# A change to a kernel

A Trainium2 kernel in raw Bass. Each change is traced through the code before it is run; then its result is given, and at the end why.

## The inputs

From the reference program:

~~~python
kernel_name = 'mk_macaron_d1_jaxref_r8_f149ac'
_drawn_inputs = setup_inputs
def setup_inputs(seed: int=0):
    np.random.seed(seed)
    _w = jnp.asarray
    def _L0_attn_setup():
        import jax, jax.numpy as jnp
        import numpy as np
        H = 512
        D = H // 4
        key = jax.random.key(seed)
        k1, k2, k3, k4, k5 = jax.random.split(key, 5)
        x = jax.random.normal(k1, (4, 512, H), dtype=jnp.float32)
        s_in = 1.0 / np.sqrt(H)
        Wqkv = jax.random.normal(k2, (H, 3 * D), dtype=jnp.float32) * s_in
        bqkv = jax.random.normal(k3, (3 * D,), dtype=jnp.float32) * 0.01
        Wo = jax.random.normal(k4, (D, H), dtype=jnp.float32) * (1.0 / np.sqrt(D))
        bo = jax.random.normal(k5, (H,), dtype=jnp.float32) * 0.01
        return {'x': x, 'Wqkv': Wqkv, 'bqkv': bqkv, 'Wo': Wo, 'bo': bo}
    _L0_attn_in = _L0_attn_setup()
    def _L0_ffn_setup():
        import jax, jax.numpy as jnp
        import numpy as np
        TOP_K = 2
        key = jax.random.key(seed)
        k0, k1, k2 = jax.random.split(key, 3)
        B, S, D, H, E = (4, 256, 512, 512, 8)
        sc = 1.0 / np.sqrt(D).astype(np.float32)
        x = jax.random.normal(k0, (B, S, D), dtype=jnp.float32)
        W_gate = jax.random.normal(k1, (D, E), dtype=jnp.float32) * sc
        b_gate = jnp.zeros((E,), dtype=jnp.float32)
        W_e = jax.random.normal(k2, (E, D, H), dtype=jnp.float32) * sc
        b_e = jnp.zeros((E, H), dtype=jnp.float32)
        return {'x': x, 'W_gate': W_gate, 'b_gate': b_gate, 'W_e': W_e, 'b_e': b_e}
    _L0_ffn_in = _L0_ffn_setup()
    _d = {'L0_attn_x': _L0_attn_in['x'], 'L0_attn_Wqkv': _L0_attn_in['Wqkv'], 'L0_attn_bqkv': _L0_attn_in['bqkv'], 'L0_attn_Wo': _L0_attn_in['Wo'], 'L0_attn_bo': _L0_attn_in['bo'], 'L0_ffn_W_gate': _L0_ffn_in['W_gate'], 'L0_ffn_b_gate': _L0_ffn_in['b_gate'], 'L0_ffn_W_e': _L0_ffn_in['W_e'], 'L0_ffn_b_e': _L0_ffn_in['b_e']}
    _x0 = _d['L0_attn_x']
    _d['L0_attn_x'] = jax.random.normal(jax.random.fold_in(jax.random.key(seed), 1), (4, 256, 512), dtype=_x0.dtype)
    del _x0
    return _d
def setup_inputs(seed=0):
    import zlib
    import numpy as np
    out = dict(_drawn_inputs(seed))
    spreads = {'L0_ffn_b_gate': (0.0, 0.1), 'L0_ffn_b_e': (0.0, 0.1)}
    factors = {'L0_attn_bqkv': 2.964, 'L0_attn_bo': 4.171}
    for name, (base, spread) in spreads.items():
        noise = np.random.default_rng([zlib.crc32(name.encode()), seed]).standard_normal(out[name].shape)
        drawn = base * np.exp(spread * noise) if base else spread * noise
        out[name] = jnp.asarray(drawn.astype(out[name].dtype))
    for name, factor in factors.items():
        out[name] = (out[name] * factor).astype(out[name].dtype)
    return out
~~~

## The kernel

This version passes the check below. Parts that the changes do not touch are left out, as marked.

~~~python
from contextlib import ExitStack
import concourse.bass as bass
from concourse import mybir
P = 128
ALU = mybir.AluOpType
ACT = mybir.ActivationFunctionType
F32 = mybir.dt.float32
F32R = mybir.dt.float32r
BF16 = mybir.dt.bfloat16
I32 = mybir.dt.int32
U32 = mybir.dt.uint32
AX_X = mybir.AxisListType.X
EPS = 1e-5
TOP_K = 2
def macaron_kernel(nc, x_in, w_qkv, b_qkv, w_o, b_o, w_gate, b_gate, w_e, b_e, out):
    B, S, H = x_in.shape
    E, _, HO = w_e.shape
    D = w_o.shape[0]
    T = B * S
    NT = T // P
    NC = H // P
    TB = S // P
    J = NT * TOP_K
    JB = TB * TOP_K
    NS = T * TOP_K // P + E - 1
    WE = NC * H
# ... lines 27 to 32 stand in the diff
    out_rows = out.rearrange("b s h -> (b s) h")
    with ExitStack() as ctx:
        def sb(name, shape, dt=F32, at=ctx):
            return at.enter_context(nc.sbuf_tensor(name, shape, dt))
        def psum(name, shape):
            return ctx.enter_context(nc.psum_tensor(name, shape, F32))
        def sem(name):
            return ctx.enter_context(nc.semaphore(name))
        xn_dram = [nc.dram_tensor(f"xn_dram{f}", [T, H], F32, kind="Internal") for f in range(2)]
        z_dram = [nc.dram_tensor(f"z_dram{f}", [TOP_K * T, H], F32, kind="Internal") for f in range(2)]
        XN = 4
        XG = 3
        YB = 3
        ZB = 2
        MR = 8
        x = sb("x", [P, NT, H])
        whi = sb("whi", [P, E * WE], F32R)
        with ExitStack() as loading:
            raw = sb("raw", [P, E * WE], at=loading)
# ... lines 52 to 58 stand in the diff
        wg = sb("wg", [P, NC, E])
        bg = sb("bg", [E, 1])
        bv_bc = sb("bv_bc", [P, D])
# ... lines 62 to 64 left out
        var_eps = sb("var_eps", [P, MR])
        rstd = sb("rstd", [P, MR])
        neg_half = sb("neg_half", [P, TB])
# ... lines 68 to 73 stand in the diff
        ones = sb("ones", [P, P], BF16)
        iota_e = sb("iota_e", [P, E])
        iota_r = sb("iota_r", [P, P], BF16)
        iota_t = sb("iota_t", [P, NS])
        thresh = sb("thresh", [P, E, NT])
# ... lines 79 to 103 stand in the diff
        pinv = sb("pinv", [P, TB])
        with ExitStack() as shared:
            xn = sb("xn", [P, XN, H], at=shared)
# ... lines 107 to 119 stand in the diff
                v_ring = [sb(f"v{i}", [P, TB, D], at=part) for i in range(2)]
                prob = sb("prob", [P, TB, S], at=part)
                pt = sb("pt", [P, TB, S], at=part)
                ot = prob[:, 0, :]
                z_rows = sb("z_rows", [P, ZB, TOP_K, H], at=part)
        with ExitStack() as shared:
            xg = sb("xg", [P, XG, H], at=shared)
            xt_hi = sb("xt_hi", [P, 2, H], F32R, at=shared)
# ... lines 128 to 139 stand in the diff
        v_ps = psum("v_ps", [P, 512])
        sp_ps = psum("sp_ps", [P, 512])
        g_ps = psum("g_ps", [P, 512])
        rk_ps = psum("rk_ps", [P, 512])
        y_ps = [y0_ps, qk_ps]
# ... lines 145 to 147 left out
        rank = rk_ps[:, 0:(NT + 1) * E].rearrange("p (t e) -> p t e", e=E)
        list_ps = g_ps[:, 0:2 * NS].rearrange("p (a t) -> p a t", a=2)
        PE_CONSTS = 3
        CONSTS = 12 + YB
# ... lines 152 to 157 left out
        const_made = sem("const_made")
# ... lines 159 to 169 left out
        xn_stored = [sem(f"xn_stored{s}") for s in range(NT)]
        tp_full = sem("tp_full")
# ... lines 172 to 181 left out
        row_made = sem("row_made")
        row_hot_made = sem("row_hot_made")
# ... lines 184 to 186 left out
        sent_made = sem("sent_made")
        gathered = [sem(f"gathered{s}") for s in range(XG)]
        xt_made = sem("xt_made")
        exp_done = sem("exp_done")
# ... lines 191 to 197 stand in the diff
        bo_added = sem("bo_added")
        qk_done = sem("qk_done")
        qk_copied = sem("qk_copied")
# ... lines 201 to 207 left out
        ot_done = sem("ot_done")
# ... lines 209 to 214 left out
        tp_uses = [u for b in range(B) for u in of("g0", b)] + [("exp0", t) for t in range(NS)]
        tp_uses += of("att", 0)
        norms = [u for b in range(B) for u in of("g0", b)] + of("att", 0) + of("att", 1)
        for b in range(B):
            tp_uses += (of("att", b + 1) if b + 1 < B else []) + (of("g1", b - 1) if b else [])
            norms += (of("g1", b - 1) if b else []) + (of("att", b + 2) if b + 2 < B else [])
        norms += of("g1", B - 1)
        tp_uses += of("g1", B - 1) + [("exp1", t) for t in range(NS)]
        use_no = {u: n for n, u in enumerate(tp_uses)}
        norm_no = {u: n for n, u in enumerate(norms)}
        def xn_slot(n):
            return n if n < NT else n % XN
        def xn_at(n):
            s = xn_slot(n)
            return xn[:, s, :] if s < XN else xn_more[:, s - XN, :]
        def last_in_slot(n):
# ... lines 231 to 237 stand in the diff
        WARM_ATT = 14
        AHEAD = 5
        DVE_HALVES = [1, 3, 5, 7, 12, 13, 14, 15]
# ... lines 241 to 244 left out
        def split_lo(eng, n, done):
            eng.wait_ge(hi_made, n + 1)
            eng.tensor_tensor(half(wlo, n), half(raw, n), half(whi, n).bitcast(F32),
                              ALU.subtract).then_inc(done, 1)
        HEAD, STEP = 2, 6
        LOOPS = (NS - 1 - HEAD) // STEP
        REST = HEAD + LOOPS * STEP
        def slot_uses(ring, s):
            return sum(1 for t in range(NS) if t % ring == s)
        block = ctx.enter_context(nc.Block())
        @block.sync
        def _(sp):
            for b in range(B):
                sp.dma_start(x[:, TB * b:TB * (b + 1), :],
                             x_rows[b * S:(b + 1) * S, :].rearrange("(t p) h -> p t h", p=P)
                             ).then_inc(x_in_sem[b], 16)
            for n in range(2 * E):
                if n >= AHEAD:
                    sp.wait_ge(hi_made, n - AHEAD + 1)
                rows = w_e[n // 2].rearrange("(c p) h -> p c h", p=P)
                sp.dma_start(half(raw, n).rearrange("p (c h) -> p c h", h=H),
                             rows[:, NC // 2 * (n % 2):NC // 2 * (n % 2 + 1), :]
                             ).then_inc(raw_in[n], 16)
            sp.wait_ge(gathered[XG - 1], 16)
            sp.dma_start(wqkv[:], w_qkv.rearrange("(c p) n -> p c n", p=P)).then_inc(att_in, 16)
            sp.dma_start(wo[:], w_o).then_inc(att_in, 16)
            sp.dma_start(bqk[:], b_qkv[0:2 * D].rearrange("(j d) -> d j", j=2),
# ... lines 272 to 305 stand in the diff
            for s in range(YB):
                sp.wait_ge(scattered[s], 16 * 2 * slot_uses(YB, s))
            sp.wait_ge(out_stored, 16 * NT)
        @block.gpsimd
        def _(pool):
            steps = [0]
            def link(ins):
                steps[0] += 1
                ins.then_inc(const_step, 1)
                pool.wait_ge(const_step, steps[0])
            pool.memset(ones_row[:], 1.0).then_inc(const_made, 1)
            link(pool.memset(ident[:], 0.0))
            pool.affine_select(out=ident[:], in_=ident[:], compare_op=ALU.not_equal, fill=1.0, base=0,
                               pattern=[[-1, P]], channel_multiplier=1).then_inc(const_made, 1)
            link(pool.memset(ones[:], 1.0))
            pool.affine_select(out=before[:], in_=ones[:], compare_op=ALU.is_gt, fill=0.0, base=0,
                               pattern=[[1, P]], channel_multiplier=-1).then_inc(const_made, 1)
            pool.memset(neg_half[:], -0.5).then_inc(const_made, 1)
            pool.iota(iota_e[:], pattern=[[1, E]], base=0, channel_multiplier=0,
                      allow_small_or_imprecise_dtypes=True).then_inc(const_made, 1)
            pool.iota(iota_r[:], pattern=[[1, P]], base=0, channel_multiplier=0,
                      allow_small_or_imprecise_dtypes=True).then_inc(const_made, 1)
            pool.iota(iota_t[:], pattern=[[1, NS]], base=0, channel_multiplier=0,
                      allow_small_or_imprecise_dtypes=True).then_inc(const_made, 1)
            pool.iota(thresh[:], pattern=[[0, E], [P, NT]], base=0, channel_multiplier=0,
                      allow_small_or_imprecise_dtypes=True).then_inc(const_made, 1)
            pool.iota(part_id[:], pattern=[[0, 1]], base=0, channel_multiplier=1,
                      allow_small_or_imprecise_dtypes=True).then_inc(const_made, 1)
            pool.iota(place_id[:].rearrange("p (t k) -> p t k", k=TOP_K), pattern=[[P, NT], [T, TOP_K]],
                      base=-NO_PAIR, channel_multiplier=0,
# ... lines 336 to 342 stand in the diff
            def deviations(kind, b):
                n = norm_no[(kind, TB * b)]
                s = n % MR
# ... lines 346 to 350 left out
            def gather(f, t):
                if t >= XG:
                    pool.wait_ge(tp_full, use_no[(f"exp{f}", t - XG)] + 1)
                pool.indirect_dma_start(
                    out=xg[:, t % XG, :], out_offset=None, in_=xn_dram[f][:, :],
                    in_offset=bass.IndirectOffsetOnAxis(ap=tok[:, t:t + 1], axis=0)
                ).then_inc(gathered[t % XG], 16)
            def scatter(f, t):
                pool.wait_ge(yrow_made, f * NS + t + 1)
                pool.indirect_dma_start(
                    out=z_dram[f][:, :], out_offset=bass.IndirectOffsetOnAxis(ap=place[:, t:t + 1], axis=0),
                    in_=yrow[:, t % YB, :], in_offset=None, bounds_check=TOP_K * T - 1, oob_is_err=False
                ).then_inc(scattered[t % YB], 16)
            def experts(f):
                pool.wait_ge(tok_made, f + 1)
                for s in range(NT):
                    pool.wait_ge(xn_stored[s], 16 * stores_from(s, len(norms) if f else NT))
                for t in range(XG + 1):
                    gather(f, t)
                for t in range(NS):
# ... lines 371 to 382 stand in the diff
                    pool.wait_ge(xn_made, norm_no[("att", i)] + 1)
# ... lines 384 to 390 stand in the diff
            for n in POOL_HALVES:
                split_lo(pool, n, lo_made_pool)
            experts(0)
# ... lines 394 to 396 left out
            add_bo(0)
            add_bo(1)
# ... lines 399 to 405 stand in the diff
                    deviations("att", b + 2)
# ... lines 407 to 414 stand in the diff
            act.dma_start(wg[:], w_gate.rearrange("(c p) e -> p c e", p=P)).then_inc(gate_in, 16)
            act.dma_start(bg[:], b_gate.rearrange("(e a) -> e a", a=1),
# ... lines 417 to 425 left out
            def copy_gate(f, b):
                for i in range(TB * b, TB * (b + 1)):
# ... lines 428 to 431 left out
                    act.wait_ge(tp_full, n + 1)
                    act.activation(xt_gate[:, :, (i % TB) * P:(i % TB + 1) * P],
                                   tp_ps[n % 2][:].rearrange("p (c t) -> p c t", c=NC),
                                   ACT.Copy).then_inc(tp_copied, 1)
            def copy_logits(f, b):
# ... lines 437 to 440 left out
                act.activation(logit_t[:], gate_ps, ACT.Identity, bias=bg[:]).then_inc(gate_copied, 1)
            def copy_att(b):
                for i in range(TB * b, TB * (b + 1)):
# ... lines 444 to 446 left out
                    act.wait_ge(tp_full, n + 1)
                    act.activation(xt_att[:, :, (i % TB) * P:(i % TB + 1) * P],
                                   tp_ps[n % 2][:].rearrange("p (c t) -> p c t", c=NC),
# ... lines 450 to 454 left out
            def experts(f):
                n0 = use_no[(f"exp{f}", 0)]
                def hi_rows(t, full, done):
                    act.wait_ge(tp_full, full)
                    if done is not None:
                        act.wait_ge(exp_done, done)
# ... lines 461 to 477 stand in the diff
                with act.Fori(1, LOOPS) as r:
# ... lines 479 to 485 stand in the diff
                act.wait_ge(qk_done, b + 1)
                if b:
                    act.wait_ge(score_done, b)
                for j in range(2):
                    act.activation(qk[:, j, :], qk_ps[:, j * S:(j + 1) * S], ACT.Identity,
                                   bias=bqk[:, j:j + 1]).then_inc(qk_copied, 1)
            def softmax(b):
# ... lines 493 to 496 left out
                for q in range(TB):
                    act.activation(prob[:, q, :], sp_ps[:, q * S:(q + 1) * S], ACT.Exp,
                                   bias=nmax[:, q:q + 1], scale=SCALE,
# ... lines 500 to 513 left out
            for e in BE_ACT:
                act.wait_ge(be_done, e + 1)
                act.activation(be_bc[:, e * H:(e + 1) * H], be_ps[e % len(be_ps)][:], ACT.Copy
# ... lines 517 to 521 left out
            for b in range(B):
                if b + 1 < B:
                    copy_att(b + 1)
                if b == 0:
                    for s in range(YB):
                        act.wait_ge(scattered[s], 16 * slot_uses(YB, s))
# ... lines 528 to 547 left out
        def _(pe):
            def warm_up(n, bank=rk_ps):
                for _ in range(n):
                    pe.matmul(bank[:], ones[:], ones[:].unsqueeze(1).broadcast_to([P, 4, P]),
                              start=True, stop=True)
            def broadcast_be(e):
                if e >= len(be_ps):
                    pe.wait_ge(be_copied, e - len(be_ps) + 1)
                pe.matmul(be_ps[e % len(be_ps)][:], ones_row[:], be_bc[0:1, e * H:(e + 1) * H],
                          start=True, stop=True).then_inc(be_done, 1)
            def transpose_xn(kind, b):
                for i in range(TB * b, TB * (b + 1)):
# ... lines 560 to 566 left out
                    for c in range(NC):
                        last = pe.transpose(tp_ps[n % 2][:, c * P:(c + 1) * P],
                                            xn_at(m)[:, c * P:(c + 1) * P], ident[:])
                    last.then_inc(tp_full, 1)
            exp_uses = {n: int(kind[-1]) * NS + t for n, (kind, t) in enumerate(tp_uses) if kind[:3] == "exp"}
            def gate(f, b):
# ... lines 573 to 575 left out
                for c in range(NC):
                    last = pe.matmul(gate_ps, wg[:, c, :], xt_gate[:, c, :],
                                     start=(c == 0), stop=(c == NC - 1))
# ... lines 579 to 584 left out
            def count(f, b):
# ... lines 586 to 588 left out
                elif f:
                    pe.wait_ge(rank_read, B + 1)
                for i in range(TB * b, TB * (b + 1)):
                    for k in range(TOP_K):
                        pe.matmul(rank[:, i, :], before[:], onehot[:, i, k, :],
                                  start=(i == 0 and k == 0), stop=False, skip_group_check=True)
                        rest = onehot[:, i, k, :].unsqueeze(1).broadcast_to([P, NT - i, E])
                        last = pe.matmul(rank[:, i + 1:NT + 1, :], ones[:], rest,
                                         start=False, stop=(i == NT - 1 and k == TOP_K - 1),
                                         skip_group_check=True)
                last.then_inc(rank_done, 1)
            def token_list(f):
                pe.wait_ge(mark_made, 2 * (f + 1))
                for j in range(J):
                    if j % JB == 0:
                        pe.wait_ge(row_hot_made, (f * J + j) // JB + 1)
                    last = pe.matmul(list_ps, row_hot[:, j, :], mark[:, :, j, :],
                                     start=(j == 0), stop=(j == J - 1))
                last.then_inc(list_done, 1)
                warm_up(WARM[f])
            def experts(f):
                n0 = use_no[(f"exp{f}", 0)]
                def transposes(t, landed, free_sem, free):
                    pe.wait_ge(gathered[t % XG], landed)
                    pe.wait_ge(free_sem, free)
                    for c in range(NC):
                        last = pe.transpose(tp_ps[(n0 + t) % 2][:, c * P:(c + 1) * P],
                                            xg[:, t % XG, c * P:(c + 1) * P], ident[:])
                    last.then_inc(tp_full, 1)
                def product(t, tile_no, copied, made, read):
                    e = pe.value_load(eid[0:1, bass.ds(tile_no, 1)], min_val=0, max_val=E - 1)
                    pe.wait_ge(tp_copied, copied)
# ... lines 621 to 633 stand in the diff
                    return 16 * (f * slot_uses(XG, t % XG) + t // XG + 1)
                def tile(t):
                    if t + 1 < NS:
                        if t:
# ... lines 638 to 644 stand in the diff
                    warm_up(WARM_SPLIT)
                    pe.wait_ge(lo_made_dve, len(DVE_HALVES))
# ... lines 647 to 651 left out
                with pe.Fori(0, LOOPS) as r:
                    for j in range(STEP):
                        t = HEAD + j
# ... lines 655 to 661 stand in the diff
                pe.wait_ge(tp_copied, use_no[("att", TB * (b + 1) - 1)] + 1)
# ... lines 663 to 669 stand in the diff
                    for c in range(NC):
                        last = pe.matmul(qk_ps[:, j * S:(j + 1) * S], wqkv[:, c, j * D:(j + 1) * D],
                                         xt_att[:, c, :], start=(c == 0), stop=(c == NC - 1))
                last.then_inc(qk_done, 1)
            def project_v(b):
                if b:
                    pe.wait_ge(v_made, b)
                for i in range(TB):
                    for c in range(NC):
                        last = pe.matmul(v_ps[:, i * D:(i + 1) * D], xt_att[:, c, i * P:(i + 1) * P],
                                         wqkv[:, c, 2 * D:3 * D], start=(c == 0), stop=(c == NC - 1))
# ... lines 681 to 703 left out
            def project_out(b):
# ... lines 705 to 708 left out
                for q in range(TB):
                    pe.matmul(y_ps[q][:], ot[:, q * P:(q + 1) * P], wo[:], start=True, stop=True
                              ).then_inc(wo_done, 1)
            pe.wait_ge(const_made, PE_CONSTS)
# ... lines 713 to 715 left out
            for _ in range(2):
# ... lines 717 to 733 left out
            pe.wait_ge(z_first[0][0], 16)
# ... lines 735 to 770 left out
        def _(dve):
            steps = [0]
            def step(ins):
                steps[0] += 1
                ins.then_inc(dve_step, 1)
                return steps[0]
            def link(ins):
                dve.wait_ge(dve_step, step(ins))
            def copy_be(e):
                dve.wait_ge(be_done, e + 1)
                dve.tensor_copy(be_bc[:, e * H:(e + 1) * H], be_ps[e % len(be_ps)][:]).then_inc(be_copied, 1)
            def moments(kind, b):
                n = norm_no[(kind, TB * b)]
                s = n % MR
# ... lines 785 to 791 stand in the diff
                    dve.wait_ge(dve_step, read[i])
                    last = step(dve.bn_aggr(mv[:, s + i, :], stats[:, s + i, :]))
# ... lines 794 to 796 left out
                dve.tensor_scalar(var_eps[:, s:s + TB], mv[:, s:s + TB, 1], EPS, None,
                                  ALU.add).then_inc(var_made, 1)
            def normalise(kind, b):
                for i in range(TB * b, TB * (b + 1)):
                    n = norm_no[(kind, i)]
                    s = n % MR
                    if last_in_slot(n) is not None:
                        dve.wait_ge(tp_full, use_no[norms[last_in_slot(n)]] + 1)
# ... lines 805 to 809 left out
            def choose(f, b):
                m = f * B + b
                dve.wait_ge(logit_done, m + 1)
                tops = [step(dve.max(top[:, i, :], logit_ps[:, i, :])) for i in range(TB)]
                for i in range(TB):
                    dve.wait_ge(dve_step, tops[i])
                    last = dve.max_index(topi[:, i, :], top[:, i, :], logit_ps[:, i, :])
                    if i + 1 < TB:
# ... lines 818 to 826 stand in the diff
            def pick_rank(f, b):
                tiles = slice(TB * b, TB * (b + 1))
                dve.wait_ge(rank_done, f * B + b + 1)
                dve.tensor_tensor(picked[:, tiles], onehot[:, tiles],
                                  rank[:, tiles, :].unsqueeze(2).broadcast_to([P, TB, TOP_K, E]),
                                  ALU.mult).then_inc(rank_read, 1)
            def sum_rank(b):
                tiles = slice(TB * b, TB * (b + 1))
                return dve.tensor_reduce(rank_f[:, pair_columns(b)],
                                         picked[:, tiles].rearrange("p t k e -> p (t k) e"), AX_X, ALU.add)
            def rank_to_int(b):
                return dve.tensor_copy(rank_u[:, pair_columns(b)], rank_f[:, pair_columns(b)])
# ... lines 839 to 844 left out
            def split_rank(f, b):
                pick_rank(f, b)
                dve.wait_ge(rank_read, f * (B + 1) + b + 1)
                link(sum_rank(b))
                link(rank_to_int(b))
                rank_row(b).then_inc(row_made, 1)
                step(rank_tile(b))
            def row_hots(f, b):
                dve.wait_ge(row_made, f * B + b + 1)
                dve.tensor_tensor(row_hot[:, pair_columns(b), :],
                                  iota_r[:].unsqueeze(1).broadcast_to([P, JB, P]),
                                  slot_r[:, pair_columns(b)].unsqueeze(2).broadcast_to([P, JB, P]),
                                  ALU.is_equal).then_inc(row_hot_made, 1)
            def tile_experts(f):
                link(dve.tensor_tensor(passed[:], iota_t[0:1, :].unsqueeze(2).broadcast_to([1, NS, E]),
                                       incl[0:1, :].unsqueeze(1).broadcast_to([1, NS, E]), ALU.is_ge))
# ... lines 861 to 868 stand in the diff
                    dve.tensor_scalar(sent[:], sent_f[:], 16.0, None, ALU.mult).then_inc(sent_made, 1)
                else:
                    link(dve.tensor_scalar(sent_f[:], sent_f[:], 16.0, None, ALU.mult))
                    dve.tensor_tensor(sent[:], sent_f[:], sent_all[:], ALU.add).then_inc(sent_made, 1)
            def route(f, halves_left):
                pick_rank(f, B - 1)
                dve.tensor_tensor(above[:], rank[:, NT, :].unsqueeze(2).broadcast_to([P, E, NT]),
                                  thresh[:], ALU.is_gt).then_inc(rank_read, 1)
                dve.wait_ge(rank_read, (f + 1) * (B + 1))
                rank_step = step(sum_rank(B - 1))
                tile_step = step(dve.tensor_reduce(ntile[:], above[:], AX_X, ALU.add))
                dve.wait_ge(dve_step, rank_step)
                rank_step = step(rank_to_int(B - 1))
                dve.wait_ge(dve_step, tile_step)
                tile_step = step(dve.tensor_tensor_scan(incl[:], ntile[:], zeros_e[:], 0.0, ALU.add, ALU.add))
# ... lines 884 to 886 left out
                tile_step = step(dve.tensor_tensor(excl[:], incl[:], ntile[:], ALU.subtract))
                rank_step = step(rank_tile(B - 1))
                dve.wait_ge(dve_step, tile_step)
                link(dve.tensor_tensor(picked[:], onehot[:], excl[:].unsqueeze(1).unsqueeze(1)
                                       .broadcast_to([P, NT, TOP_K, E]), ALU.mult))
                link(dve.tensor_reduce(start_t[:], picked[:].rearrange("p t k e -> p (t k) e"), AX_X, ALU.add))
                link(dve.tensor_tensor(slot_t[:], start_t[:], rank_t[:], ALU.add))
                dve.tensor_tensor(in_tile[:], iota_t[:].unsqueeze(1).broadcast_to([P, J, NS]),
                                  slot_t[:].unsqueeze(2).broadcast_to([P, J, NS]), ALU.is_equal
                                  ).then_inc(in_tile_made, 1)
                dve.wait_ge(in_tile_made, f + 1)
                dve.tensor_tensor(mark[:, 1, :, :], in_tile[:],
                                  place_id[:].unsqueeze(2).broadcast_to([P, J, NS]),
# ... lines 900 to 904 left out
                link(dve.tensor_scalar(place_lo[:], list_ps[:, 0, :], float(NO_PAIR), None, ALU.add))
                link(dve.tensor_tensor(place[:], list_ps[:, 1, :], place_lo[:], ALU.add))
                dve.tensor_single_scalar(tok[:], place[:], T - 1, ALU.bitwise_and).then_inc(tok_made, 1)
# ... lines 908 to 912 left out
            def experts(f):
                n0 = use_no[(f"exp{f}", 0)]
                def lo_rows(t, copied):
                    dve.wait_ge(tp_copied, copied)
                    dve.tensor_tensor(xt_lo[:, t % 2, :], tp_ps[(n0 + t) % 2][:],
                                      xt_hi[:, t % 2, :].bitcast(F32), ALU.subtract).then_inc(xt_made, 1)
                def bias(t, tile_no, done, used):
                    e = dve.value_load(eid[0:1, bass.ds(tile_no, 1)], min_val=0, max_val=E - 1)
                    dve.wait_ge(exp_done, done)
                    if used is not None:
                        dve.wait_ge(yrow_made, used)
                    dve.tensor_tensor(ypre[:, t % 2, :], y_ps[t % 2][:],
                                      be_bc[:, bass.ds(e * H, H)], ALU.add).then_inc(ypre_made, 1)
# ... lines 926 to 932 stand in the diff
                    tile(t)
                with dve.Fori(0, LOOPS) as r:
                    for j in range(STEP):
                        t = HEAD + j
                        lo_rows(t + 1, r * STEP + (n0 + t + 2))
# ... lines 938 to 963 stand in the diff
                if b >= 2:
                    dve.wait_ge(ot_done, b - 1)
                dve.tensor_tensor(v_ring[b % 2][:], v_ps[:, 0:TB * D].rearrange("p (t d) -> p t d", t=TB),
                                  bv_bc[:].unsqueeze(1).broadcast_to([P, TB, D]), ALU.add
# ... lines 968 to 975 left out
            for _ in range(2):
                copy_be(biases.pop(0))
            dve.wait_ge(const_made, CONSTS)
            todo = list(DVE_HALVES)
            split_lo(dve, todo.pop(0), lo_made_dve)
            for b in range(B):
# ... lines 982 to 986 left out
                    split_lo(dve, todo.pop(0), lo_made_dve)
                if b:
# ... lines 989 to 994 stand in the diff
            moments("att", 1)
            normalise("att", 1)
            dve.wait_ge(att_in, 16 * ATT_LOADS)
            for s in range(YB):
                dve.wait_ge(scattered[s], 16 * slot_uses(YB, s))
            add_bv(0)
            for b in range(B):
# ... lines 1002 to 1004 left out
                link(dve.tensor_reduce(smax[:], sp_ps[:].rearrange("p (q k) -> p q k", q=TB), AX_X, ALU.max))
# ... lines 1006 to 1025 left out
                link(dve.reciprocal(pinv[:], psumrow[:]))
                for q in range(TB):
# ... lines 1028 to 1030 left out
                    dve.scalar_tensor_tensor(out=x[:, i, :], in0=y_ps[q][:], scalar=pinv[:, q:q + 1],
                                             in1=x[:, i, :], op0=ALU.mult, op1=ALU.add).then_inc(x_att, 1)
# ... lines 1033 to 1037 left out
            row_hots(1, B - 3)
            split_rank(1, B - 2)
            row_hots(1, B - 2)
# ... lines 1041 to 1048 stand in the diff
    import numpy as _np
    import concourse.bacc as _bacc
    from concourse import mybir as _mybir
# ... lines 1052 to 1064 left out
~~~

## The check

Each version is built for the chip and then run in the instruction-level simulator with its race detector on. The run must end, and the outputs must be finite and agree with the reference within bounds. A version can fail by a data race, a semaphore race, a deadlock, NaN or inf, wrong values, a read of memory that it has not written, or a refusal by the build. The simulator fills memory that was never written with NaN and refuses most reads of bytes that still belong to an earlier tile. The race detector takes semaphore waits and drains, with what follows from them, as order. Queue order serves between TensorE's matmuls and transposes, except in the row-tile case below; on another engine it does not order a compute instruction's write after an earlier compute instruction's read, whatever the distance. It also counts as data races, when nothing orders them, two engines on one PSUM bank and 32-partition quadrant, reads included; two matmuls from different row tiles of one tiling mode into one bank and quadrant; and two Pool instructions in which different Q7 cores both read or both write the same 16 partitions, the cores being counted from each operand's start partition. A wait on an engine's compute instruction covers its earlier compute instructions. Most reads of SBUF or PSUM bytes last written under another tensor's name are refused, padding included.

## Change 1, to the kernel above

~~~diff
--- before.py
+++ after.py
@@ -27,6 +27,8 @@
     SCALE = float(D) ** -0.5
     HALF_MEAN = 0.5 / TOP_K
     NO_PAIR = 2 * TOP_K * T
+    NB = 2
+    NY = NS - NB
     assert S == 2 * P and D == P and HO == H and H == 512 and NT <= 8 and NT % 2 == 0
     assert T & (T - 1) == 0
     x_rows = x_in.rearrange("b s h -> (b s) h")
@@ -52,7 +54,7 @@
         wlo = sb("wlo", [P, E * WE], F32R)
         be_bc = sb("be_bc", [P, E * H])
         with ExitStack() as end:
-            z_mid = sb("z_mid", [P, 2, TOP_K, H], at=end)
+            z_low = sb("z_low", [P, 2 * TOP_K, H], at=end)
         wqkv = sb("wqkv", [P, NC, 3 * D])
         wo = sb("wo", [P, H])
         bo_bc = sb("bo_bc", [P, H])
@@ -68,6 +70,7 @@
         logit_t = sb("logit_t", [E, S])
         top = sb("top", [P, TB, 8])
         topi = sb("topi", [P, TB, 8], U32)
+        chosen = sb("chosen", [P, TB, TOP_K], U32)
         onehot = sb("onehot", [P, NT, TOP_K, E], BF16)
         ident = sb("ident", [P, P])
         before = sb("before", [P, P], BF16)
@@ -79,25 +82,22 @@
         part_id = sb("part_id", [P, 1])
         place_id = sb("place_id", [P, J])
         zeros_e = sb("zeros_e", [P, E])
+        ones_row = sb("ones_row", [1, P])
         ntile = sb("ntile", [P, E])
         incl = sb("incl", [P, E])
         excl = sb("excl", [P, E])
-        rank_f = sb("rank_f", [P, J])
         rank_u = sb("rank_u", [P, J], U32)
         slot_r = sb("slot_r", [P, J], U32)
         rank_t = sb("rank_t", [P, J], U32)
-        start_t = sb("start_t", [P, J])
-        slot_t = sb("slot_t", [P, J])
-        place_lo = sb("place_lo", [P, NS])
         place = sb("place", [P, NS], U32)
         tok = sb("tok", [P, NS], U32)
         eid_f = sb("eid_f", [1, NS])
         eid = sb("eid", [1, NS], I32)
         slot_tiles = sb("slot_tiles", [1, YB, -(-NS // YB)])
-        used = sb("used", [1, YB, -(-NS // YB)])
-        sent_all = sb("sent_all", [1, YB])
-        sent_f = sb("sent_f", [1, YB])
-        sent = sb("sent", [1, YB], I32)
+        used = sb("used", [1, TOP_K * YB, -(-NS // YB)])
+        sent_all = sb("sent_all", [1, TOP_K * YB])
+        sent_f = sb("sent_f", [1, TOP_K * YB])
+        sent = sb("sent", [1, TOP_K * YB], I32)
         nmax = sb("nmax", [P, TB])
         smax = sb("smax", [P, TB])
         psumrow = sb("psumrow", [P, TB])
@@ -107,13 +107,16 @@
             xt_gate = sb("xt_gate", [P, NC, S], at=shared)
             with ExitStack() as part:
                 xn_more = sb("xn_more", [P, NT - XN, H], at=part)
-                ones_row = sb("ones_row", [1, P], at=part)
                 in_tile = sb("in_tile", [P, J, NS], at=part)
                 mark = sb("mark", [P, 2, J, NS], BF16, at=part)
                 above = sb("above", [P, E, NT], at=part)
                 passed = sb("passed", [1, NS, E], at=part)
+                start_t = sb("start_t", [P, J], at=part)
+                slot_t = sb("slot_t", [P, J], at=part)
+                place_lo = sb("place_lo", [P, NS], at=part)
                 row_hot = sb("row_hot", [P, J, P], BF16, at=part)
                 picked = sb("picked", [P, NT, TOP_K, E], at=part)
+                rank_f = sb("rank_f", [P, J], at=part)
             with ExitStack() as part:
                 xt_att = sb("xt_att", [P, NC, S], at=part)
                 qk = sb("qk", [P, 2, S], at=part)
@@ -128,12 +131,17 @@
             xt_lo = sb("xt_lo", [P, 2, H], F32R, at=shared)
             ypre = sb("ypre", [P, 2, H], at=shared)
             yrow = sb("yrow", [P, YB, H], at=shared)
-        with ExitStack() as shared:
-            z_last = sb("z_last", [P, NT - 2 - ZB, TOP_K, H], at=shared)
-        def z_slot(f, i):
-            if f == 0 or i < ZB:
-                return z_rows[:, i % ZB, :, :]
-            return z_mid[:, i - ZB, :, :] if i < ZB + 2 else z_last[:, i - ZB - 2, :, :]
+        def z_slot(i):
+            return z_rows[:, i % ZB, :, :]
+        def z_lower(i):
+            rows = z_rows[:].rearrange("p i k h -> p (i k) h")
+            return rows[:, i:i + 2, :] if i < 2 * ZB else z_low[:, i - 2 * ZB:i - 2 * ZB + 2, :]
+        def z_upper(i):
+            if i < XG:
+                return xg[:, i, :]
+            if i < XG + 2:
+                return ypre[:, i - XG, :]
+            return z_lower((i - XG - 2) // 2 * 2)[:, (i - XG - 2) % 2, :]
         tp_ps = [psum(f"tp_ps{i}", [P, 512]) for i in range(2)]
         y0_ps = psum("y0_ps", [P, 512])
         qk_ps = psum("qk_ps", [P, 512])
@@ -191,7 +199,11 @@
         ypre_made = sem("ypre_made")
         yrow_made = sem("yrow_made")
         scattered = [sem(f"scattered{s}") for s in range(YB)]
-        z_in = [[sem(f"z_loaded{f}_{s}") for s in range((ZB, NT)[f])] for f in range(2)]
+        z_in = [sem(f"z_loaded{s}") for s in range(ZB)]
+        z_lower_in = [sem(f"z_lower_loaded{i}") for i in range(NT // 2)]
+        z_upper_in = [sem(f"z_upper_loaded{i}") for i in range(NT)]
+        lower_added = sem("lower_added")
+        bias_added = sem("bias_added")
         z_first = [[sem(f"z_first{i}_{k}") for k in range(TOP_K)] for i in range(TB)]
         z_summed = sem("z_summed")
         x_ffn = sem("x_ffn")
@@ -231,7 +243,6 @@
             return next((m for m in range(n - 1, -1, -1) if xn_slot(m) == xn_slot(n)), None)
         def stores_from(s, upto):
             return sum(1 for n in range(upto) if xn_slot(n) == s and norms[n][0] != "att")
-        SUM_END = [3, 5, 7]
         MARK_AT = 13
         WARM = [14, 10]
         WARM_SPLIT = 6
@@ -272,34 +283,35 @@
                          allow_slow_non_contiguous=True).then_inc(att_in, 16)
             sp.dma_start(bv_bc[:], b_qkv[2 * D:3 * D].partition_broadcast(P)).then_inc(att_in, 16)
             sp.dma_start(bo_bc[:], b_o.partition_broadcast(P)).then_inc(att_in, 16)
-            def wait_scatters(f):
-                sp.wait_ge(sent_made, f + 1)
-                counts = [sp.value_load(sent[0:1, s:s + 1], min_val=16 * (T * TOP_K // P // YB),
+            def wait_scatters(f, k):
+                if k == 0:
+                    sp.wait_ge(sent_made, f + 1)
+                least = (T if k == 0 else T * TOP_K) // P // YB
+                counts = [sp.value_load(sent[0:1, k * YB + s:k * YB + s + 1], min_val=16 * least,
                                         max_val=16 * 2 * NS) for s in range(YB)]
                 for s in range(YB):
                     sp.wait_ge(scattered[s], counts[s])
-            def load_z(f, i):
-                ring = (ZB, NT)[f]
-                if f == 0 and i >= ZB:
-                    sp.wait_ge(x_ffn, i - ZB + 1)
-                if f and i == ZB + 2:
-                    sp.wait_ge(tp_full, len(tp_uses))
-                if f and i == ZB + 3:
-                    sp.wait_ge(exp_done, 2 * NS)
-                    sp.wait_ge(yrow_made, 2 * NS)
-                if f == 0 and i < TB:
-                    for k in range(TOP_K):
-                        sp.dma_start(z_slot(f, i)[:, k, :],
-                                     z_dram[f].rearrange("(k t p) h -> k t p h", k=TOP_K, p=P)[k, i]
-                                     ).then_inc(z_first[i][k], 16)
-                    return
-                sp.dma_start(z_slot(f, i),
-                             z_dram[f].rearrange("(k t p) h -> t p k h", k=TOP_K, p=P)[i]
-                             ).then_inc(z_in[f][i % ring], 16)
-            for f in range(2):
-                wait_scatters(f)
-                for i in range(NT):
-                    load_z(f, i)
+            def z_half(f, k):
+                return z_dram[f].rearrange("(k t p) h -> k p t h", k=TOP_K, p=P)[k]
+            for k in range(TOP_K):
+                wait_scatters(0, k)
+                for i in range(TB):
+                    sp.dma_start(z_slot(i)[:, k, :], z_half(0, k)[:, i, :]).then_inc(z_first[i][k], 16)
+            for i in range(TB, NT):
+                sp.wait_ge(x_ffn, i - ZB + 1)
+                sp.dma_start(z_slot(i), z_dram[0].rearrange("(k t p) h -> t p k h", k=TOP_K, p=P)[i]
+                             ).then_inc(z_in[i % ZB], 16)
+            wait_scatters(1, 0)
+            for i in range(0, NT, 2):
+                sp.dma_start(z_lower(i), z_half(1, 0)[:, i:i + 2, :]).then_inc(z_lower_in[i // 2], 16)
+            wait_scatters(1, 1)
+            sp.wait_ge(tp_full, len(tp_uses))
+            for i in range(NT):
+                if i == XG:
+                    sp.wait_ge(yrow_made, NS + NY)
+                if i >= XG + 2:
+                    sp.wait_ge(lower_added, (i - XG - 2) // 2 + 1)
+                sp.dma_start(z_upper(i), z_half(1, 1)[:, i, :]).then_inc(z_upper_in[i], 16)
             for i in range(NT):
                 sp.wait_ge(x_ffn, NT + i + 1)
                 sp.dma_start(out_rows[i * P:(i + 1) * P, :], x[:, i, :]).then_inc(out_stored, 16)
@@ -336,7 +348,8 @@
                       allow_small_or_imprecise_dtypes=True).then_inc(const_made, 1)
             pool.memset(zeros_e[:], 0.0).then_inc(const_made, 1)
             for s in range(YB):
-                pool.memset(sent_all[:, s:s + 1], 16.0 * slot_uses(YB, s)).then_inc(const_made, 1)
+                pool.memset(sent_all[:].rearrange("p (k s) -> p k s", k=TOP_K)[:, :, s:s + 1],
+                            16.0 * slot_uses(YB, s)).then_inc(const_made, 1)
             pool.iota(slot_tiles[:], pattern=[[1, YB], [YB, -(-NS // YB)]], base=0, channel_multiplier=0,
                       allow_small_or_imprecise_dtypes=True).then_inc(const_made, 1)
             pool.wait_ge(const_made, CONSTS)
@@ -371,12 +384,9 @@
                     if t + XG + 1 < NS:
                         gather(f, t + XG + 1)
                     scatter(f, t)
-            def sum_z(f, i):
-                if f:
-                    pool.wait_ge(z_in[1][i], 16)
-                else:
-                    pool.wait_ge(z_in[0][i % ZB], 16 * (i // ZB))
-                z = z_slot(f, i)
+            def sum_z(i):
+                pool.wait_ge(z_in[i % ZB], 16 * (i // ZB))
+                z = z_slot(i)
                 pool.tensor_tensor(z[:, 0, :], z[:, 0, :], z[:, 1, :], ALU.add).then_inc(z_summed, 1)
             def add_bo(b):
                 for i in range(TB * b, TB * (b + 1)):
@@ -384,7 +394,7 @@
                     pool.tensor_tensor(x[:, i, :], x[:, i, :], bo_bc[:], ALU.add).then_inc(bo_added, 1)
             def attention_input(b):
                 for i in range(TB * b, TB * (b + 1)):
-                    sum_z(0, i)
+                    sum_z(i)
                 deviations("att", b)
             for b in range(B):
                 deviations("g0", b)
@@ -399,7 +409,7 @@
             for b in range(B):
                 if b + 2 < B:
                     for i in range(TB * (b + 2), TB * (b + 3)):
-                        sum_z(0, i)
+                        sum_z(i)
                 if b:
                     deviations("g1", b - 1)
                 if b + 2 < B:
@@ -407,8 +417,6 @@
                     add_bo(b + 2)
             deviations("g1", B - 1)
             experts(1)
-            for i in SUM_END:
-                sum_z(1, i)
         @block.scalar
         def _(act):
             act.dma_start(be_bc[0:1, :], b_e.rearrange("(a e) h -> a (e h)", a=1)).then_inc(be_in, 16)
@@ -461,17 +469,20 @@
                     act.activation(xt_hi[:, t % 2, :], tp_ps[(n0 + t) % 2][:], ACT.Copy
                                    ).then_inc(tp_copied, 1)
                 def relu(t, made, sent):
-                    act.wait_ge(ypre_made, made)
+                    if t < NY:
+                        act.wait_ge(ypre_made, made)
+                    else:
+                        act.wait_ge(exp_done, f * NS + t + 1)
                     if sent is not None:
                         act.wait_ge(scattered[t % YB], sent)
-                    act.activation(yrow[:, t % YB, :], ypre[:, t % 2, :], ACT.Relu,
+                    act.activation(yrow[:, t % YB, :], ypre[:, t % 2, :] if t < NY else y_ps[t % 2][:], ACT.Relu,
                                    scale=HALF_MEAN).then_inc(yrow_made, 1)
                 def sent(t):
                     return 16 * (f * slot_uses(YB, t % YB) + t // YB)
                 def tile(t):
                     if t + 1 < NS:
                         hi_rows(t + 1, n0 + t + 2, f * NS + t or None)
-                    relu(t, f * NS + t + 1, sent(t) or None)
+                    relu(t, f * NY + t + 1, sent(t) or None)
                 hi_rows(0, n0 + 1, None)
                 for t in range(HEAD + STEP):
                     tile(t)
@@ -479,7 +490,7 @@
                     for j in range(STEP):
                         t = HEAD + j
                         hi_rows(t + 1, r * STEP + (n0 + t + 2), r * STEP + (f * NS + t))
-                        relu(t, r * STEP + (f * NS + t + 1), r * (16 * STEP // YB) + sent(t))
+                        relu(t, r * STEP + (f * NY + t + 1), r * (16 * STEP // YB) + sent(t))
                 for t in range(REST, NS):
                     tile(t)
             def copy_qk(b):
@@ -621,13 +632,17 @@
                     if read is not None:
                         pe.wait_ge(ypre_made, read)
                     n = 0
+                    if t >= NY:
+                        pe.matmul(y_ps[t % 2][:], ones_row[:], be_bc[0:1, bass.ds(e * H, H)],
+                                  start=True, stop=False)
+                        n = 1
                     for rows, w in ((xt_hi, whi), (xt_hi, wlo), (xt_lo, whi)):
                         if rows is xt_lo:
                             pe.wait_ge(xt_made, made)
                         for c in range(NC):
                             last = pe.matmul(y_ps[t % 2][:], rows[:, t % 2, c * P:(c + 1) * P],
                                              w[:, bass.ds(e * WE + c * H, H)],
-                                             start=(n == 0), stop=(n == 3 * NC - 1))
+                                             start=(n == 0), stop=(rows is xt_lo and c == NC - 1))
                             n += 1
                     last.then_inc(exp_done, 1)
                 def landed(t):
@@ -638,7 +653,7 @@
                             transposes(t + 1, landed(t + 1), xt_made, f * NS + t)
                         else:
                             transposes(t + 1, landed(t + 1), tp_copied, n0)
-                    product(t, t, n0 + t + 1, f * NS + t + 1, f * NS + t - 1 if f or t >= 2 else None)
+                    product(t, t, n0 + t + 1, f * NS + t + 1, f * NY + t - 1 if f or t >= 2 else None)
                 transposes(0, landed(0), tp_copied, n0 - 1)
                 pe.wait_ge(eid_made, f + 1)
                 if f == 0:
@@ -655,7 +670,7 @@
                         transposes(t + 1, r * (16 * STEP // XG) + landed(t + 1), xt_made,
                                    r * STEP + (f * NS + t))
                         product(t, r * STEP + t, r * STEP + (n0 + t + 1), r * STEP + (f * NS + t + 1),
-                                r * STEP + (f * NS + t - 1))
+                                r * STEP + (f * NY + t - 1))
                 for t in range(REST, NS):
                     tile(t)
             def project_qk(b):
@@ -663,7 +678,7 @@
                 if b:
                     pe.wait_ge(qk_copied, 2 * b)
                 else:
-                    pe.wait_ge(ypre_made, NS)
+                    pe.wait_ge(yrow_made, NS)
                 if b >= 2:
                     pe.wait_ge(x_att, TB * (b - 1))
                 for j in range(2):
@@ -785,7 +800,7 @@
                 read = []
                 for i in range(TB):
                     if (kind, b) == ("att", 0):
-                        add_z(0, i)
+                        add_z(i)
                         dve.wait_ge(x_ffn, i + 1)
                     read.append(step(dve.bn_stats(stats[:, s + i, :], x[:, TB * b + i, :])))
                 for i in range(TB):
@@ -818,9 +833,11 @@
                         step(last)
                 last.then_inc(logit_read, 1)
                 dve.wait_ge(logit_read, m + 1)
+                step(dve.tensor_tensor(chosen[:, :, 0:1], topi[:, :, 0:1], topi[:, :, 1:2], ALU.min))
+                link(dve.tensor_tensor(chosen[:, :, 1:2], topi[:, :, 0:1], topi[:, :, 1:2], ALU.max))
                 dve.tensor_tensor(onehot[:, TB * b:TB * (b + 1), :, :],
                                   iota_e[:].unsqueeze(1).unsqueeze(1).broadcast_to([P, TB, TOP_K, E]),
-                                  topi[:, :, 0:TOP_K].unsqueeze(3).broadcast_to([P, TB, TOP_K, E]),
+                                  chosen[:].unsqueeze(3).broadcast_to([P, TB, TOP_K, E]),
                                   ALU.is_equal).then_inc(onehot_made, 1)
             def pair_columns(b):
                 return slice(JB * b, JB * (b + 1))
@@ -861,8 +878,11 @@
                 link(dve.tensor_reduce(eid_f[:], passed[:], AX_X, ALU.add))
                 dve.tensor_scalar(eid[:], eid_f[:], float(E - 1), None, ALU.min).then_inc(eid_made, 1)
             def count_sent(f):
-                link(dve.tensor_tensor(used[:], slot_tiles[:],
-                                       incl[0:1, E - 1:E].unsqueeze(2).broadcast_to([1, YB, -(-NS // YB)]),
+                n = -(-NS // YB)
+                link(dve.tensor_tensor(used[:].rearrange("p (k s) n -> p k (s n)", k=TOP_K),
+                                       slot_tiles[:].rearrange("p s n -> p (s n)").unsqueeze(1)
+                                       .broadcast_to([1, TOP_K, YB * n]),
+                                       incl[0:1, E - 2:E].unsqueeze(2).broadcast_to([1, TOP_K, YB * n]),
                                        ALU.is_lt))
                 link(dve.tensor_reduce(sent_f[:], used[:], AX_X, ALU.add))
                 if f == 0:
@@ -926,7 +946,8 @@
                 def tile(t):
                     if t + 1 < NS:
                         lo_rows(t + 1, n0 + t + 2)
-                    bias(t, t, f * NS + t + 1, f * NS + t - 1 if f or t >= 2 else None)
+                    if t < NY:
+                        bias(t, t, f * NS + t + 1, f * NS + t - 1 if f or t >= 2 else None)
                 dve.wait_ge(eid_made, f + 1)
                 lo_rows(0, n0 + 1)
                 for t in range(HEAD):
@@ -938,26 +959,16 @@
                         bias(t, r * STEP + t, r * STEP + (f * NS + t + 1), r * STEP + (f * NS + t - 1))
                 for t in range(REST, NS):
                     tile(t)
-            def add_z(f, i):
-                if f == 0 and i < TB:
-                    for k in range(TOP_K):
-                        dve.wait_ge(z_first[i][k], 16)
-                        done = dve.tensor_tensor(x[:, i, :], x[:, i, :], z_slot(0, i)[:, k, :], ALU.add)
-                        if k + 1 < TOP_K:
-                            link(done)
-                    done.then_inc(x_ffn, 1)
-                elif f == 0 or i in SUM_END:
-                    dve.wait_ge(z_summed, NT - TB + SUM_END.index(i) + 1 if f else i - TB + 1)
-                    dve.tensor_tensor(x[:, i, :], x[:, i, :], z_slot(f, i)[:, 0, :], ALU.add
-                                      ).then_inc(x_ffn, 1)
+            def add_z(i):
+                if i < TB:
+                    dve.wait_ge(z_first[i][1], 16)
+                    dve.tensor_tensor(x[:, i, :], x[:, i, :], z_slot(i)[:, 1, :], ALU.add).then_inc(x_ffn, 1)
                 else:
-                    dve.wait_ge(z_in[1][i], 16)
-                    link(dve.tensor_tensor(x[:, i, :], x[:, i, :], z_slot(1, i)[:, 0, :], ALU.add))
-                    dve.tensor_tensor(x[:, i, :], x[:, i, :], z_slot(1, i)[:, 1, :], ALU.add
-                                      ).then_inc(x_ffn, 1)
+                    dve.wait_ge(z_summed, i - TB + 1)
+                    dve.tensor_tensor(x[:, i, :], x[:, i, :], z_slot(i)[:, 0, :], ALU.add).then_inc(x_ffn, 1)
             def add_z_batch(b):
                 for i in range(TB * b, TB * (b + 1)):
-                    add_z(0, i)
+                    add_z(i)
                 dve.wait_ge(x_ffn, TB * (b + 1))
             def add_bv(b):
                 dve.wait_ge(v_done, b + 1)
@@ -989,6 +1000,9 @@
                     row_hots(0, b - 1)
             route(0, todo)
             experts(0)
+            for i in range(TB):
+                dve.wait_ge(z_first[i][0], 16)
+                link(dve.tensor_tensor(x[:, i, :], x[:, i, :], z_slot(i)[:, 0, :], ALU.add))
             moments("att", 0)
             normalise("att", 0)
             add_z_batch(1)
@@ -1041,8 +1055,13 @@
             choose(1, B - 1)
             route(1, [])
             experts(1)
+            for i in range(0, NT, 2):
+                dve.wait_ge(z_lower_in[i // 2], 16)
+                dve.tensor_tensor(x[:, i:i + 2, :], x[:, i:i + 2, :], z_lower(i), ALU.add).then_inc(lower_added, 1)
             for i in range(NT):
-                add_z(1, i)
+                dve.wait_ge(lower_added, i // 2 + 1)
+                dve.wait_ge(z_upper_in[i], 16)
+                dve.tensor_tensor(x[:, i, :], x[:, i, :], z_upper(i), ALU.add).then_inc(x_ffn, 1)
 _INS = ['L0_attn_x', 'L0_attn_Wqkv', 'L0_attn_bqkv', 'L0_attn_Wo', 'L0_attn_bo',
         'L0_ffn_W_gate', 'L0_ffn_b_gate', 'L0_ffn_W_e', 'L0_ffn_b_e']
 def kernel(**inputs):
~~~

### Trace

1. Hunks in order.
 - `NB = 2`, `NY = NS - NB`; with NS=23, NY=21.
 - `z_mid` becomes `z_low`, also 8192 B a partition.
 - `chosen` is new; `ones_row` leaves `part`; `start_t`, `slot_t`, `place_lo`, `rank_f` enter it; `used`, `sent_all`, `sent_f`, `sent` double.
 - `z_last` goes; `z_lower` and `z_upper` view `z_rows`, `z_low`, `xg`, `ypre`.
 - Semaphores `z_in`, `z_lower_in`, `z_upper_in`, `lower_added`, `bias_added` (not used in the printed lines).
 - SP: scatter waits and z loads split by k.
 - Pool: `sent_all` memset, `sum_z` for f=0 only.
 - ACT: relu of tiles 21 and 22 reads PSUM. PE: a K=1 bias matmul for those tiles; `read` counts use NY; `project_qk` waits on `yrow_made`.
 - DVE: sorted experts, per-k counts, no bias for tiles 21 and 22, k=0 adds after `experts(0)`, new final adds.

2. Space. Large tensors: x 16384, whi and wlo 131072, be_bc 16384, wqkv+wo+bo_bc 10240, shared area 32768 (xn 8192, xt_gate 4096, second part 20480). Sum 206848. Small ones padded to 32 B come to about 5984, with bqk, stats and mv estimated since their lines are left out. Total about 212832 against about 208 KiB. Growth is about 352 B (ones_row +512, chosen +32, used +96, four moved tensors -288). It just fits on this sum.

3. Overlay of the moved tensors. Offsets in the shared area: xn_more 12288, in_tile 20480, mark 21952, above 23424, passed 23680, start_t 24416, slot_t 24480, place_lo 24544–24640, row_hot to 28736, picked to 29248, rank_f to 29312. Opposite lie xg 0–6144, xt_hi to 10240, xt_lo to 14336, ypre to 18432, yrow to 24576, and z_rows 24576–32768. Is rank_f hit by z_rows slot 1 during f=1? It is written by `sum_rank` right after `pick_rank` writes `picked`, which lies in the same slot 1, and is consumed at once by `rank_to_int`. DVE's last f=0 use of z_rows is closed by `dve.wait_ge(x_ffn, TB * (b + 1))`. Where the loop calls `split_rank(1, 0)` is left out, but `picked` was already in that slot.

4. start_t, slot_t and place_lo overlap yrow slot 2 and pt. yrow slot 2 is first written by relu(2), behind `ypre_made`, a DVE increment later than all their reads. The pt side is written in `route(1)` after `above`, which lay over pt before too.

5. Are the k=0 counts right? `chosen` puts the lower expert at k=0, hence at most 6, so every k=0 pair is in a tile below `incl[E-2]`. There are T=1024 such pairs, at least 8 tiles, so slots get at least 2: `least` = 8//3 = 2 holds. k=1 uses `incl[E-1]`, at least 16 tiles, 16//3 = 5. Tiles of expert 7 still scattering hit only rows T and above; the k=0 load reads rows 0..T-1. Padding scatters already ran beside loads and skip their out-of-bounds rows.

6. `chosen`: U32 min and max of values under 8 are exact in fp32. Both writes precede onehot through `link`, whose wait covers the earlier `step`. The next call writes it after waiting on `logit_read`, a later DVE instruction. Swapping k only reorders a sum of two.

7. `sent` is read by SP twice per f. Can DVE's f=1 write overtake the f=0, k=1 read? DVE first waits `z_first[i][1]`, whose DMA SP issues after that read. Closed.

8. Counts through the tiles. PE product t waits `ypre_made >= f*NY + t - 1`, the bias of t-2: t=2 gives 1, t=21 gives 20, t=22 gives 21. relu(20) waits 21. Middle trip r=1, j=0 (tile 8): relu waits 6+2+1=9. f=1: t=0 needs 20, already there; that bank's later users are `project_out` outputs, read by DVE before the g1 rows that f=1 gathers. `ypre_made` ends at 42; hidden lines might wait for it, which the printed lines do not show.

9. Tile 21 on ACT: `hi_rows(22)` needs exp_done 21, then relu(21) needs 22; PE's product(21) needs nothing later of ACT than `hi_rows(21)`, issued in ACT's tile 20. No cycle. The banks: relu(21) reads y_ps[1], relu(22) y_ps[0]; the next writer there, `project_qk(0)`, waits `pe.wait_ge(yrow_made, NS)`.

10. Removing bias(21), bias(22) removes DVE's waits on exp_done 22 and 23. What did they protect? xt_hi slot 0 (6144–8192), read by product(22), equals xn slot 3, written by `normalise("att", 1)`, n=11. That follows `add_z_batch(1)`, which waits `z_summed` from Pool, whose sums follow `scatter(0, 22)` and its `pool.wait_ge(yrow_made, f * NS + t + 1)`; relu(22) had waited exp_done 23. Ordered. xn slots 0 to 2 cover xg only, and `lo_rows(22)` waited for the copy of transpose 22. `lo_rows(22)` overwrites xt_lo slot 0 after bias(20) waited exp_done 21. xt_att over xt_lo slot 1 is written by ACT itself after its exp_done wait.

11. Bias matmul: ones_row [1,128] by be_bc[0:1, 512], fp32, N=512 in one bank, start=True; the F32R products follow with start=False and one stop at xt_lo, c=3. Is K=1 beside K=128 a row-tile conflict? These are not two row tiles of one tiling mode, so queue order stands; the Trainium skill's PSUM page has a `first_mm` matmul clear the bank's `has_written` bits on all quadrants written, and M=128 writes all four. be_bc row 0 after `copy_be` and ACT's copies for `BE_ACT` holds the same bias. Its writers precede DVE's bias reads, which PE has awaited through `ypre_made`. ones_row is now outside the overlays, so attention leaves it whole for f=1.

12. f=0 loads: z_rows k halves land after a scatter, hence after row_hot, picked and place_lo were read. The k=0 add is linked before the k=1 add. i=2 waits x_ffn 1, and `sum_z(2)` waits z_in[0] at 16, i=4 at 32, i=7 z_in[1] at 48.

13. f=1 end. z_lower(0), (2) use z_rows; (4), (6) use z_low over wqkv and wo, last read in attention, before any f=1 scatter. z_upper 0..2 use xg behind `tp_full, len(tp_uses)`. i=3 waits yrow_made 44, so relu(20), the last ypre reader, is done. i=5 and 6 wait lower_added 1, i=7 waits 2, matching z_lower(0) and z_lower(2). DVE's lower adds wait only for lower loads, so no cycle. Each upper add waits `lower_added, i // 2 + 1`, then raises x_ffn up to 16 for the stores.

14. `sent_all` memset over both k keeps one increment per slot, so CONSTS = 15 stands. `used` as [1,2,24] matches both broadcasts.

15. Nothing found fails. The riskiest new access is xn over xt_hi after the lost exp_done waits, closed by `pool.wait_ge(yrow_made, f * NS + t + 1)` ahead of `z_summed`. Remaining doubt lies in the tight space sum and in hidden waits on `ypre_made`. The forecast is a pass.

Verdict before the run: it passes the check (chance of passing: 80 in 100).

### Result

The version passed the check. It also gave the right result on a Trainium2 chip.

## Why change 1 passed

A near version failed with a data race:

~~~text
RaceCondition: Single-core race (core 0)
WRITE(row_hot) without proper synchronization with prior op READ(pt) which is PE instruction #694, but this WRITE is only synchronized with PE instructions through #688.
Prior Instruction I-2463 :  PE Matmult out=[dt.float32@sp_ps_set:[[512, 128], [1, 256]]] in=[dt.float32@pt_set+256:[[512, 128], [1, 256]], dt.float32@v1_set+128:[[256, 128], [1, 128]]] start_tensor_calc=False stop_tensor_calc=True tile_size=(128, 128) tile_position=(0, 0)  update:S[ot_done]++1
[cut]
~~~

From that version to this one:

~~~diff
--- before.py
+++ after.py
@@ -112,10 +112,10 @@
                 above = sb("above", [P, E, NT], at=part)
                 passed = sb("passed", [1, NS, E], at=part)
+                start_t = sb("start_t", [P, J], at=part)
+                slot_t = sb("slot_t", [P, J], at=part)
+                place_lo = sb("place_lo", [P, NS], at=part)
                 row_hot = sb("row_hot", [P, J, P], BF16, at=part)
                 picked = sb("picked", [P, NT, TOP_K, E], at=part)
-                place_lo = sb("place_lo", [P, NS], at=part)
                 rank_f = sb("rank_f", [P, J], at=part)
-                slot_t = sb("slot_t", [P, J], at=part)
-                start_t = sb("start_t", [P, J], at=part)
             with ExitStack() as part:
                 xt_att = sb("xt_att", [P, NC, S], at=part)
~~~

The place most easily broken is the shared area, where `ones_row` (512 B) left its place behind `xn_more` in the first `part`. With NS = 23, `in_tile`, `mark`, `above` and `passed` now end at byte 24416. In the second `part`, `xt_att`, `qk`, `v_ring`, `prob` and `pt` put `pt` at 22528–24576.

In the near version `row_hot` follows `passed` and starts at 24416, so its first 160 bytes lie over the end of `pt`. They belong to column 0, which `row_hots(1, 0)` writes (likely the write blamed). The message names that pair: the write of `row_hot` is ordered with PE only through #688, while matmul #694 still reads `pt`.

Here `start_t`, `slot_t` and `place_lo` (64 + 64 + 96 B padded) come first, so `row_hot` starts at 24640, past `pt`. Those three are written only in `route`: `route(0)` runs before attention, and `route(1)` after the attention reads of `pt`. In the kernel before the change the 512 bytes of `ones_row` held `row_hot` at 24928.

The rule, from the message, is that a write over bytes another engine reads needs a wait reaching that read. Placement removes the overlap, so no wait is needed. Harm on a chip from the near version is not run.

The trace in hindsight. Step 3 came nearest: it lists offsets that put `row_hot` at 24640. But it tests only `rank_f` against the opposite side, and step 4 tests only the three small tensors against `pt`. That `row_hot` clears `pt` by 64 bytes is never said, and step 15 names `xn` over `xt_hi` as riskiest.

Step 9's "the next writer there, `project_qk(0)`" holds for `y_ps[1]` only: the printed lines write `y_ps[0]` next in `project_out`. The other counts recompute.

Step 2 rested on estimated sizes and step 8 on unseen waits on `ypre_made`; the pass settles both doubts, as it does the K=1 matmul of step 11.

To carry over. When a tensor leaves the front of an overlaid area, recompute the start of every later tensor there and compare each with what the other side still reads when it is written, above all those written while the other phase runs.
